# A change to a kernel

A Trainium2 kernel in raw Bass. Each change is traced through the code before it is run; then its result is given, and at the end why.

## The inputs

From the reference program:

~~~python
kernel_name = 'mk_flamingo_gated_d4_seqx_r4_ca3a4e'
~~~

The reference program's inputs, by name, type and shape:

~~~text
x: float32 [2, 1024, 256]
ctx_512: float32 [2, 64, 128]
g_xattn: float32 [4]
g_ffn: float32 [4]
L0_xattn_Wq: float32 [256, 1024]
L0_xattn_Wk: float32 [128, 1024]
L0_xattn_Wv: float32 [128, 1024]
L0_xattn_Wo: float32 [1024, 256]
L0_xattn_bo: float32 [256]
L0_ffn_Wr: float32 [256, 8]
L0_ffn_W1: float32 [8, 256, 1024]
L0_ffn_W2: float32 [8, 1024, 256]
L1_xattn_Wq: float32 [256, 256]
L1_xattn_bq: float32 [256]
L1_xattn_Wk: float32 [128, 256]
L1_xattn_bk: float32 [256]
L1_xattn_Wv: float32 [128, 256]
L1_xattn_bv: float32 [256]
L1_ffn_base_W: float32 [256, 256]
L1_ffn_base_b: float32 [256]
L1_ffn_disc_mu: float32 [8, 256]
L1_ffn_disc_sigma: float32 [8, 256]
L1_ffn_down_W: float32 [8, 256, 64]
L1_ffn_down_b: float32 [8, 64]
L1_ffn_up_W: float32 [8, 64, 256]
L1_ffn_up_b: float32 [8, 256]
L1_ffn_conv_W: float32 [8, 256, 256]
L1_ffn_conv_b: float32 [8, 256]
L2_xattn_Wq: float32 [256, 256]
L2_xattn_Wkv: float32 [512, 128]
L2_xattn_Wo: float32 [256, 256]
L2_ffn_U1: float32 [256, 64]
L2_ffn_V1: float32 [64, 1024]
L2_ffn_b1: float32 [1024]
L2_ffn_U2: float32 [1024, 64]
L2_ffn_V2: float32 [64, 256]
L2_ffn_b2: float32 [256]
L3_xattn_ln1_g: float32 [256]
L3_xattn_ln1_b: float32 [256]
L3_xattn_ln2_g: float32 [256]
L3_xattn_ln2_b: float32 [256]
L3_xattn_a1_wq: float32 [16, 256, 32]
L3_xattn_a1_wk: float32 [16, 256, 32]
L3_xattn_a1_wv: float32 [16, 256, 32]
L3_xattn_a1_li1_w: float32 [512, 256]
L3_xattn_a1_li1_b: float32 [256]
L3_xattn_a1_lnx_g: float32 [256]
L3_xattn_a1_lnx_b: float32 [256]
L3_xattn_a1_lny_g: float32 [256]
L3_xattn_a1_lny_b: float32 [256]
L3_xattn_a1_ln3_g: float32 [256]
L3_xattn_a1_ln3_b: float32 [256]
L3_xattn_a1_li2_w: float32 [256, 1024]
L3_xattn_a1_li2_b: float32 [1024]
L3_xattn_a1_li3_w: float32 [1024, 256]
L3_xattn_a1_li3_b: float32 [256]
L3_xattn_a2_wq: float32 [16, 256, 32]
L3_xattn_a2_wk: float32 [16, 128, 32]
L3_xattn_a2_wv: float32 [16, 128, 32]
L3_xattn_a2_li1_w: float32 [512, 256]
L3_xattn_a2_li1_b: float32 [256]
L3_xattn_a2_lnx_g: float32 [256]
L3_xattn_a2_lnx_b: float32 [256]
L3_xattn_a2_lny_g: float32 [128]
L3_xattn_a2_lny_b: float32 [128]
L3_xattn_a2_ln3_g: float32 [256]
L3_xattn_a2_ln3_b: float32 [256]
L3_xattn_a2_li2_w: float32 [256, 1024]
L3_xattn_a2_li2_b: float32 [1024]
L3_xattn_a2_li3_w: float32 [1024, 256]
L3_xattn_a2_li3_b: float32 [256]
L3_ffn_ln_gamma: float32 [256]
L3_ffn_ln_beta: float32 [256]
L3_ffn_router_w: float32 [256, 8]
L3_ffn_gate_up_w: float32 [8, 256, 2048]
L3_ffn_down_w: float32 [8, 1024, 256]
L3_ffn_shared_gate_up_w: float32 [256, 512]
L3_ffn_shared_down_w: float32 [256, 256]
~~~

## The kernel

This version passes the check below. Parts that the changes do not touch are left out, as marked.

~~~python
from contextlib import ExitStack
import concourse.bass as bass
from concourse import mybir
F32 = mybir.dt.float32
I32 = mybir.dt.int32
BF16 = mybir.dt.bfloat16
ALU = mybir.AluOpType
ACT = mybir.ActivationFunctionType
AX_X = mybir.AxisListType.X
P = 128
D = 256
DC = D // P
B = 2
T = 2048
TILES = T // P
PAIRS = TILES // 2
TOK = T // B
KEYS = 64
# ... lines 19 to 22 left out
PAIR = 2 * P
# ... lines 24 to 29 left out
    def sem(name):
        taken.append(nc.alloc_semaphore(f"{stage}_{name}"))
        return taken[-1]
# ... lines 33 to 36 left out
def make_core(nc, ctx):
    def sb(name, shape, dtype=F32):
        return ctx.enter_context(nc.sbuf_tensor(name, shape, dtype))
    return {
        "nc": nc,
        "x": sb("x_tokens", [P, TILES, D]),
        "xt": sb("x_features", [P, DC, T]),
        "xn": sb("xn_tokens", [P, TILES, D]),
# ... lines 45 to 47 left out
        "ctx_t": sb("ctx_t", [P, B * KEYS]),
        "ctx_norm_t": sb("ctx_norm_t", [P, B * KEYS]),
        "areas": [sb(f"weights{n}", [P, words]) for n, words in enumerate(AREA_WORDS)],
        "ps": ctx.enter_context(nc.psum_tensor("banks", [P, 8, 512], F32)),
# ... lines 52 to 73 left out
def tiles_of(tensor):
    return lambda i: tensor[:, i, :]
# ... lines 76 to 93 left out
        last = eng.tensor_tensor(y, t, y, ALU.mult)
# ... lines 95 to 110 left out
def layer_norm(core, ctx, sem, name, on_vector=False):
    nc, ps = core["nc"], core["ps"]
    def sb(part, shape):
        return ctx.enter_context(nc.sbuf_tensor(f"{name}_{part}", shape, F32))
# ... lines 115 to 127 left out
        last = nc.vector.bn_aggr(mv[:, p, 1, :], stats[:, p, 1, :])
# ... lines 129 to 156 left out
    def store(act, j, dsts, bank=7):
        act.wait_ge(turned, j + 1)
        for dst, gamma, beta in dsts:
            if gamma is None:
                last = nc.scalar.activation(dst[:, :, PAIR * j:PAIR * (j + 1)],
                                            ps[:, bank, :].rearrange("p (c n) -> p c n", c=DC), ACT.Copy)
            else:
                for c in range(DC):
                    last = nc.scalar.activation(
                        dst[:, c, PAIR * j:PAIR * (j + 1)], ps[:, bank, c * PAIR:(c + 1) * PAIR],
                        ACT.Identity, bias=beta[:, c:c + 1], scale=gamma[:, c:c + 1])
        last.then_inc(stored, 1)
    return measure, root, normalise, turn, store, stored
def opening(core, a, ctx, sem):
    nc, ps = core["nc"], core["ps"]
    def sb(name, shape):
        return ctx.enter_context(nc.sbuf_tensor(f"open_{name}", shape, F32))
# ... lines 174 to 187 left out
    def scalar(act):
# ... lines 189 to 200 left out
        for j in range(PAIRS):
            act.wait_ge(x_turned, j + 1)
            nc.scalar.activation(core["xt"][:, :, PAIR * j:PAIR * (j + 1)],
                                 ps[:, 6 + j % 2, :].rearrange("p (c n) -> p c n", c=DC), ACT.Copy).then_inc(x_stored, 1)
    def gpsimd(pool):
        nc.gpsimd.memset(core["ident"][:, :], 0.0).then_inc(ident_zero, 1)
        pool.wait_ge(ident_zero, 1)
        nc.gpsimd.affine_select(out=core["ident"][:, :], in_=core["ident"][:, :], compare_op=ALU.not_equal,
                                fill=1.0, base=0, pattern=[[-1, P]], channel_multiplier=1).then_inc(ident_made, 1)
    def vector(dve):
# ... lines 211 to 227 left out
        for i in range(TILES):
            nc.vector.tensor_scalar(core["xn"][:, i, :], core["x"][:, i, :], mv[:, i, 0:1], rs[:, i:i + 1],
                                    ALU.subtract, ALU.mult).then_inc(x_normalised, 1)
        dve.wait_ge(gates_made, 1)
    def tensor(pe):
# ... lines 233 to 237 left out
        for j in range(PAIRS):
# ... lines 239 to 241 left out
            for c in range(DC):
                for u in range(2):
                    last = nc.tensor.transpose(ps[:, 6 + j % 2, c * PAIR + u * P:c * PAIR + (u + 1) * P],
                                               core["xn"][:, 2 * j + u, c * P:(c + 1) * P], core["ident"][:, :])
# ... lines 246 to 248 left out
    return {"sync": sync, "scalar": scalar, "gpsimd": gpsimd, "vector": vector, "tensor": tensor}
def stage_attention(core, a, name, width, scale, plan, following, source, out_tile, gate, bias,
                    norm_out, context, opens=False):
    nc, ps = core["nc"], core["ps"]
    HEADS = 16
# ... lines 254 to 259 stand in the diff
        _, weights_in, weights_total, (finish, bias_row, gb) = plan
        wq_t, wo, turns, wk, wv = finish(sb)
        sem, clear_semaphores = named_semaphores(nc, name)
        w_turned, w_stored = sem("w_turned"), sem("w_stored")
        mask_set, mask_made = sem("mask_set"), sem("mask_made")
        kv_ready, kv_stored, blocks_made = sem("kv_ready"), sem("kv_stored"), sem("blocks_made")
        fold_ready, fold_stored = sem("fold_ready"), sem("fold_stored")
        bias_made, bias_added = sem("bias_made"), sem("bias_added")
# ... lines 268 to 279 stand in the diff
        pt = sb("pt", [P, 2, HK])
        gamma, beta = (gb[:, 0, :], gb[:, 1, :]) if norm_out else (None, None)
        folds = []
        for c in range(chunks):
            for b in range(B):
                for dc in range(DC):
# ... lines 286 to 292 stand in the diff
        before = opening(core, a, ctx, sem) if opens else {}
        with nc.Block() as block:
            @block.sync
            def _(sp):
                if opens:
# ... lines 298 to 301 left out
            def _(pool):
                if opens:
                    before["gpsimd"](pool)
                nc.gpsimd.memset(mask[:, :], 1.0).then_inc(mask_set, 1)
                pool.wait_ge(mask_set, 1)
                nc.gpsimd.affine_select(out=mask[:, :], in_=mask[:, :], compare_op=ALU.is_ge, fill=0.0, base=0,
                                        pattern=[[-width, per]], channel_multiplier=1).then_inc(mask_set, 1)
                pool.wait_ge(mask_set, 2)
# ... lines 310 to 315 stand in the diff
                    if bias:
                        for u in range(2):
                            i = 2 * j + u
                            last = nc.gpsimd.tensor_tensor(out_tile(i), source(i), bias_row[:, :], ALU.add)
                        last.then_inc(bias_added, 1)
# ... lines 321 to 324 left out
            def _(pe):
# ... lines 326 to 328 left out
                for n, (srcs, _) in enumerate(turns):
                    if n >= 2:
                        pe.wait_ge(w_stored, n - 1)
                    for q, src in enumerate(srcs):
                        last = nc.tensor.transpose(ps[:, n % 2, q * P:(q + 1) * P], src, core["ident"][:, :])
                    last.then_inc(w_turned, 1)
                pe.wait_ge(w_stored, len(turns))
# ... lines 336 to 345 stand in the diff
                        if c + 1 < chunks:
                            keys_values(c + 1)
                        pe.wait_ge(blocks_made, c + 1)
                    if n >= 4:
                        pe.wait_ge(fold_stored, n - 3)
# ... lines 351 to 357 stand in the diff
                            pe.wait_ge(centred, i - 1)
                        for h in range(2):
                            for dc in range(DC):
                                last = nc.tensor.matmul(ps[:, 2 * (i % 2) + h, :], core["xt"][:, dc, i * P:(i + 1) * P],
                                                        fold_q[:, b, dc, h * 512:(h + 1) * 512],
                                                        start=(dc == 0), stop=(dc == DC - 1))
                        last.then_inc(scores_ready, 1)
                    if 1 <= i <= TILES:
                        k = i - 1
                        pe.wait_ge(probs_ready, k + 1)
                        if k >= 1:
                            pe.wait_ge(probs_stored, k)
                        for c in range(HK // P):
                            last = nc.tensor.transpose(ps[:, 4 + c // 4, (c % 4) * P:(c % 4 + 1) * P],
# ... lines 372 to 380 stand in the diff
                            pe.wait_ge(out_added, k)
                        for c in range(HK // P):
                            last = nc.tensor.matmul(ps[:, 6, 0:D],
                                                    pt[:, k % 2, c * P:(c + 1) * P],
                                                    fold_v[:, k // (TILES // B), c, :],
                                                    start=(c == 0), stop=(c == HK // P - 1))
                        last.then_inc(out_ready, 1)
            @block.scalar
            def _(act):
                if opens:
                    before["scalar"](act)
                for n, (srcs, dst) in enumerate(turns):
                    act.wait_ge(w_turned, n + 1)
# ... lines 394 to 400 stand in the diff
                    if n % per_chunk == 0 and c + 1 < chunks:
# ... lines 402 to 408 stand in the diff
                    if 1 <= i <= TILES:
# ... lines 410 to 420 stand in the diff
                    before["vector"](dve)
                dve.wait_ge(weights_in, weights_total)
                if not bias:
                    pass
                elif gate is None:
# ... lines 426 to 444 stand in the diff
                        nc.vector.tensor_reduce(sm[:, k % 2, :], ex[:, k % 2], AX_X, ALU.add)
                        dve.drain()
                        nc.vector.reciprocal(sm[:, k % 2, :], sm[:, k % 2, :])
                        dve.drain()
                        nc.vector.tensor_tensor(ex[:, k % 2], ex[:, k % 2],
                                                sm[:, k % 2, :].unsqueeze(2).to_broadcast([P, HEADS, KEYS]),
                                                ALU.mult).then_inc(probs_ready, 1)
                    if i < TILES:
                        dve.wait_ge(scores_ready, i + 1)
                        scores = ps[:, 2 * (i % 2):2 * (i % 2) + 2, :].rearrange("p a (h k) -> p (a h) k", k=KEYS)
                        nc.vector.tensor_reduce(mx[:, i % 2, :], scores, AX_X, ALU.max)
                        dve.drain()
                        if i >= 2:
                            dve.wait_ge(probs_turned, i - 1)
# ... lines 459 to 468 stand in the diff
                        out = ps[:, 6, 0:D]
                        if gate is None:
                            nc.vector.tensor_tensor(out_tile(k), out, out_tile(k), ALU.add).then_inc(out_added, 1)
                        else:
                            nc.vector.scalar_tensor_tensor(out_tile(k), out, gate, out_tile(k), ALU.mult,
                                                           ALU.add).then_inc(out_added, 1)
                        if k % 2 == 1:
                            dve.drain()
                            norm_measure(dve, k // 2, out_tile)
        clear_semaphores()
def attention_weights(a, layout, bias, norm_out):
    def make(carve):
# ... lines 481 to 484 left out
        if norm_out:
            loads = loads + [(gb[:, k, :], columns(a[n])) for k, n in enumerate(norm_out)]
        return loads, (finish, bias_row, gb)
    return make
def layout_l0(a):
    def layout(carve):
        wq, wk, wv, wo = carve([P, DC, 1024]), carve([P, 1024]), carve([P, 1024]), carve([P, 8, D])
        loads = [(wq[:, :, :], a["L0_xattn_Wq"].rearrange("(c p) n -> p c n", p=P)),
                 (wk[:, :], a["L0_xattn_Wk"]), (wv[:, :], a["L0_xattn_Wv"]),
                 (wo[:, :, :], a["L0_xattn_Wo"].rearrange("(c p) n -> p c n", p=P))]
        def finish(sb):
# ... lines 496 to 498 left out
            return wq_t, wo, turns, wk, wv
# ... lines 500 to 505 left out
def copy_bank(nc, dst, bank_ap):
    return nc.scalar.activation(dst, bank_ap, ACT.Copy)
def experts_weights(a, router, affine=None, shared=None):
    def make(carve):
        wr, gb, s1, s2 = carve([P, DC, E]), None, None, None
        loads = [(wr[:, :, :], a[router].rearrange("(c p) e -> p c e", p=P))]
        if affine:
            gb = carve([P, 2, DC])
            loads += [(gb[:, k, :], columns(a[n])) for k, n in enumerate(affine)]
# ... lines 515 to 520 left out
def stage_experts(core, a, name, *, top, rows_tiles, capacity, plan, following, w1, w2, swiglu, gate,
                  norm_behind=True):
    nc, ps = core["nc"], core["ps"]
# ... lines 524 to 526 left out
    xs = nc.dram_tensor(f"{name}_rows", [ROWS, D], F32, kind="Internal").ap()
    ys = nc.dram_tensor(f"{name}_results", [ROWS + P, D], F32, kind="Internal").ap()
    with ExitStack() as ctx:
        def sb(part, shape, dtype=F32):
            return ctx.enter_context(nc.sbuf_tensor(f"{name}_{part}", shape, dtype))
        sem, clear_semaphores = named_semaphores(nc, name)
# ... lines 533 to 543 left out
        out_ready, y_stored = sem("out_ready"), sem("y_stored")
        gathered, added = [sem(f"gathered{q}") for q in range(4)], sem("added")
        if norm_behind:
            norm_measure, norm_root, norm_normalise, norm_turn, norm_store, norm_stored = layer_norm(core, ctx, sem, name + "_norm", on_vector=True)
# ... lines 548 to 593 left out
        with nc.Block() as block:
            @block.sync
            def _(sp):
# ... lines 597 to 610 left out
                def load(jj, p):
# ... lines 612 to 617 left out
                    sp.wait_ge(out_ready, t - 1)
# ... lines 619 to 642 left out
            def _(pool):
# ... lines 644 to 646 left out
                nc.gpsimd.iota(iota_e[:, :], [[1, E]], base=0, channel_multiplier=0,
                               allow_small_or_imprecise_dtypes=True).then_inc(made, 1)
                nc.gpsimd.iota(iota_t[:, :], [[1, rows_tiles]], base=0, channel_multiplier=0,
                               allow_small_or_imprecise_dtypes=True).then_inc(made, 1)
                pool.wait_ge(made, 5)
                nc.gpsimd.affine_select(out=tri[:, :], in_=tri[:, :], compare_op=ALU.is_gt, fill=0.0, base=0,
                                        pattern=[[1, P]], channel_multiplier=-1).then_inc(made, 1)
                pool.wait_ge(zeroed, 16 * (zero_loads + 1))
                pool.wait_ge(slots_made, 1)
                for k in range(top):
                    for i in range(TILES):
                        pool.indirect_dma_start(xs, bass.IndirectOffsetOnAxis(ap=slot[:, k, i:i + 1], axis=0),
                                                core["xn"][:, i, :], None, bounds_check=ROWS - 1,
# ... lines 660 to 681 left out
            def _(pe):
                pe.wait_ge(weights_in, weights_total)
                for i in range(TILES):
                    for dc in range(DC):
                        last = nc.tensor.matmul(ps[:, 0, i * E:(i + 1) * E], core["xt"][:, dc, i * P:(i + 1) * P],
# ... lines 687 to 694 left out
                if shared:
                    for j in range(PAIRS + 1):
                        if j < PAIRS:
                            for f in range(SC):
# ... lines 699 to 701 left out
                                for h in range(2):
                                    for dc in range(DC):
                                        last = nc.tensor.matmul(
                                            ps[:, 1 + n % 2, h * PAIR:(h + 1) * PAIR],
                                            s1[:, dc, h * FS + f * P:h * FS + (f + 1) * P],
                                            core["xt"][:, dc, PAIR * j:PAIR * (j + 1)],
# ... lines 708 to 744 left out
                def output(jj, p):
# ... lines 746 to 755 left out
                    last.then_inc(out_ready, 1)
# ... lines 757 to 778 left out
                        norm_turn(pe, j, tiles_of(core["xn"]))
            @block.scalar
            def _(act):
# ... lines 782 to 800 left out
                def activate(jj, p):
                    t = 2 * jj + p
                    for f in range(FC):
# ... lines 804 to 806 left out
                        else:
                            act.wait_ge(hid_ready, FC * t + (f + 1))
                            if f == 0 and later(t):
                                act.wait_ge(out_ready, t - 1)
                            nc.scalar.activation(ht[:, p, f, :], ps[:, f % 4, 0:PAIR], ACT.Relu).then_inc(hid_stored, 1)
                def store_y(jj, p):
                    t = 2 * jj + p
                    act.wait_ge(out_ready, t + 1)
                    if later(t):
                        act.wait_ge(y_sent[p], 16 * jj)
                    copy_bank(nc, yt[:, p].rearrange("p u d -> p (u d)"), ps[:, 4 + p, :]).then_inc(y_stored, 1)
# ... lines 818 to 840 left out
            def _(dve):
# ... lines 842 to 966 left out
                if swiglu:
# ... lines 968 to 970 left out
                    def multiply(t, p, f):
                        dve.wait_ge(silued, FC * t + (f + 1))
                        if f == 0 and later(t):
                            dve.wait_ge(out_ready, t - 1)
# ... lines 975 to 1000 left out
def one_head_weights(a):
    def make(carve):
        wq, wq_t = carve([P, DC, D]), carve([P, DC, D])
        wk, wv = carve([P, D]), carve([P, D])
# ... lines 1005 to 1010 left out
def stage_one_head(core, a, plan, following):
    nc, ps = core["nc"], core["ps"]
    gate = core["gate_attn"][:, 1:2]
    BK = B * KEYS
    with ExitStack() as ctx:
        _, weights_in, weights_total, (wq, wq_t, wk, wv, bq, bk, bv) = plan
        def sb(part, shape):
            return ctx.enter_context(nc.sbuf_tensor(f"l1a_{part}", shape, F32))
        sem, clear_semaphores = named_semaphores(nc, "l1a")
        zeroed, w_ready, w_stored = sem("zeroed"), sem("w_ready"), sem("w_stored")
        kv_ready, kv_stored, fold_ready, fold_stored = sem("kv_ready"), sem("kv_stored"), sem("fold_ready"), sem("fold_stored")
        values_made = sem("values_made")
        scores_ready, centred, exped = sem("scores_ready"), sem("centred"), sem("exped")
        probs_ready, probs_turned, probs_stored = sem("probs_ready"), sem("probs_turned"), sem("probs_stored")
        out_ready, out_added = sem("out_ready"), sem("out_added")
        norm_measure, norm_root, norm_normalise, norm_turn, norm_store, norm_stored = layer_norm(core, ctx, sem, "l1a_norm", on_vector=True)
# ... lines 1027 to 1031 left out
        pt = sb("pt", [P, 2, PAIR])
# ... lines 1033 to 1035 left out
        with nc.Block() as block:
# ... lines 1037 to 1043 left out
            def _(pe):
# ... lines 1045 to 1053 left out
                nc.tensor.matmul(ps[:, 2, 0:D], core["ctx_t"][:, :], wv[:, :], start=True, stop=True).then_inc(kv_ready, 1)
                pe.wait_ge(w_stored, 1)
                pe.wait_ge(kv_stored, 1)
                pe.wait_ge(values_made, 1)
# ... lines 1058 to 1066 left out
                for j in range(PAIRS + 3):
# ... lines 1068 to 1079 left out
                    if 1 <= j <= PAIRS:
                        k = j - 1
                        pe.wait_ge(probs_ready, k + 1)
                        if k >= 1:
                            pe.wait_ge(probs_stored, k)
# ... lines 1085 to 1089 left out
                        norm_turn(pe, j - 3, tiles_of(core["xn"]))
                    if 2 <= j <= PAIRS + 1:
                        k = j - 2
                        pe.wait_ge(probs_stored, k + 1)
                        if k >= 2:
                            pe.wait_ge(out_added, k - 1)
# ... lines 1096 to 1098 left out
                        last.then_inc(out_ready, 1)
            @block.scalar
            def _(act):
                act.wait_ge(w_ready, 1)
                copy_bank(nc, wq_t[:, :, :].rearrange("p c d -> p (c d)"), ps[:, 0, :]).then_inc(w_stored, 1)
                act.wait_ge(kv_ready, 1)
# ... lines 1105 to 1109 left out
                copy_bank(nc, fold_q[:, :, :].rearrange("p c k -> p (c k)"), ps[:, 3, 0:DC * BK]).then_inc(fold_stored, 1)
                copy_bank(nc, score_bias[:, :], ps[:, 4, 0:BK]).then_inc(fold_stored, 1)
                for j in range(PAIRS + 3):
# ... lines 1113 to 1115 left out
                    if 1 <= j <= PAIRS:
                        k = j - 1
                        act.wait_ge(probs_turned, k + 1)
                        if k >= 2:
                            act.wait_ge(out_ready, k - 1)
                        copy_bank(nc, pt[:, k % 2, :], ps[:, 4, 0:PAIR]).then_inc(probs_stored, 1)
# ... lines 1122 to 1124 left out
            def _(dve):
                dve.wait_ge(weights_in, weights_total)
                nc.vector.tensor_copy(bq_wide[:, :, :], bq[:, :].unsqueeze(2).to_broadcast([P, DC, P]))
                dve.wait_ge(kv_ready, 1)
                nc.vector.tensor_tensor(values[:, :], ps[:, 2, 0:D], bv[:, :], ALU.add).then_inc(values_made, 1)
                dve.wait_ge(fold_stored, 2)
                dve.wait_ge(zeroed, 1)
                for j in range(PAIRS + 3):
# ... lines 1133 to 1154 left out
                    if 2 <= j <= PAIRS + 1:
                        k = j - 2
                        dve.wait_ge(out_ready, k + 1)
                        x2 = pair_of(core["x"], k)
                        nc.vector.scalar_tensor_tensor(x2, ps[:, 5 + k % 2, :], gate, x2, ALU.mult,
                                                       ALU.add).then_inc(out_added, 1)
# ... lines 1161 to 1164 left out
def adapter_weights(a):
    R = 64
    def make(carve):
        base = carve([P, DC, D])
# ... lines 1169 to 1177 left out
def stage_adapter(core, a, plan, following):
    nc, ps = core["nc"], core["ps"]
    gate = core["gate_ffn"][:, 1:2]
    R = 64
    with ExitStack() as ctx:
        _, weights_in, weights_total, (base, base_row, mu, sigma, down_b, up_b, conv_b) = plan
        def sb(part, shape, dtype=F32):
            return ctx.enter_context(nc.sbuf_tensor(f"l1f_{part}", shape, dtype))
        sem, clear_semaphores = named_semaphores(nc, "l1f")
# ... lines 1187 to 1192 left out
        hid_ready, hid_stored, out_ready, out_added = sem("hid_ready"), sem("hid_stored"), sem("out_ready"), sem("out_added")
        norm_measure, norm_root, norm_normalise, norm_turn, norm_store, norm_stored = layer_norm(core, ctx, sem, "l1f_norm", on_vector=True)
# ... lines 1195 to 1245 left out
        with nc.Block() as block:
# ... lines 1247 to 1276 left out
            def _(pe):
# ... lines 1278 to 1306 left out
                for j in range(PAIRS + 3):
# ... lines 1308 to 1316 left out
                    if 1 <= j <= PAIRS:
                        k = j - 1
                        pe.wait_ge(hid_stored, k + 1)
                        if k >= 2:
                            pe.wait_ge(out_added, k - 1)
# ... lines 1322 to 1325 left out
                                nc.tensor.matmul(out, core["xt"][:, dc, i * P:(i + 1) * P], base_t[:, dc, :],
                                                 start=(dc == 0), stop=False)
                            last = nc.tensor.matmul(out, ht[:, k % 2, u * P:(u + 1) * P], fold[:, k // (PAIRS // B), :],
                                                    start=False, stop=True)
                        last.then_inc(out_ready, 1)
                    if j >= 3:
                        norm_turn(pe, j - 3, tiles_of(core["xn"]))
            @block.scalar
            def _(act):
# ... lines 1335 to 1339 left out
                nc.scalar.activation(junk[:, 0:1], core["xt"][:, 0, 0:1], ACT.Copy).then_inc(squares_made, 1)
                act.wait_ge(inv_turned, 1)
                copy_bank(nc, inv_t[:, :, :, :].rearrange("p k c e -> p (k c e)"), ps[:, 2, 0:3 * DC * E]).then_inc(means_wide, 1)
                act.wait_ge(hot_turned, 1)
                copy_bank(nc, hot_t[:, :, :].rearrange("e b n -> e (b n)"), ps[0:E, 2, 0:B * P]).then_inc(hot_stored, 1)
# ... lines 1345 to 1353 left out
                for j in range(PAIRS + 3):
                    if j < PAIRS:
                        act.wait_ge(hid_ready, j + 1)
                        if j >= 2:
                            act.wait_ge(out_ready, j - 1)
# ... lines 1359 to 1363 left out
            def _(dve):
# ... lines 1365 to 1410 left out
                for j in range(PAIRS + 3):
                    if 2 <= j <= PAIRS + 1:
                        k = j - 2
                        dve.wait_ge(out_ready, k + 1)
                        dve.wait_ge(bias_added, k + 1)
                        x2 = pair_of(core["x"], k)
                        nc.vector.scalar_tensor_tensor(x2, ps[:, 4 + k % 2, :], gate, x2, ALU.mult,
                                                       ALU.add).then_inc(out_added, 1)
# ... lines 1419 to 1422 left out
def layout_l2(a):
    def layout(carve):
# ... lines 1425 to 1428 left out
        def finish(sb):
            wkv_t, wo = sb("wkv_t", [P, 2, D]), sb("wo", [P, DC, D])
# ... lines 1431 to 1436 left out
def low_rank_weights(a):
    R = 64
# ... lines 1439 to 1447 left out
def stage_low_rank(core, a, plan, following):
    nc, ps = core["nc"], core["ps"]
    gate = core["gate_ffn"][:, 2:3]
    R = 64
    with ExitStack() as ctx:
        _, weights_in, weights_total, (u1, v1, u2, v2, b1, b2) = plan
        def sb(part, shape):
            return ctx.enter_context(nc.sbuf_tensor(f"l2f_{part}", shape, F32))
        sem, clear_semaphores = named_semaphores(nc, "l2f")
        zeroed, bias_made, bias_added = sem("zeroed"), sem("bias_made"), sem("bias_added")
        p_ready, p_stored, hid_ready, hid_stored = sem("p_ready"), sem("p_stored"), sem("hid_ready"), sem("hid_stored")
        q_ready, q_stored, out_ready, out_added = sem("q_ready"), sem("q_stored"), sem("out_ready"), sem("out_added")
        norm_measure, norm_root, norm_normalise, norm_turn, norm_store, norm_stored = layer_norm(core, ctx, sem, "l2f_norm", on_vector=True)
# ... lines 1461 to 1463 left out
        with nc.Block() as block:
# ... lines 1465 to 1481 left out
            def _(pe):
# ... lines 1483 to 1488 left out
                        last = nc.tensor.matmul(ps[:, 6 + j % 2, 0:PAIR], u1[:, dc, :], core["xt"][:, dc, PAIR * j:PAIR * (j + 1)],
                                                start=(dc == 0), stop=(dc == DC - 1))
# ... lines 1491 to 1499 left out
                def output(k):
                    pe.wait_ge(q_stored, k + 1)
                    if k >= 1:
                        pe.wait_ge(out_added, k)
# ... lines 1504 to 1506 left out
                    last.then_inc(out_ready, 1)
# ... lines 1508 to 1524 left out
            def _(act):
                act.wait_ge(weights_in, weights_total)
                def store_p(j):
# ... lines 1528 to 1530 left out
                    copy_bank(nc, pr[:, j % 2, :], ps[:, 6 + j % 2, 0:PAIR]).then_inc(p_stored, 1)
                store_p(0)
                for j in range(PAIRS + 1):
# ... lines 1534 to 1543 left out
                    if 1 <= j <= PAIRS:
                        k = j - 1
                        act.wait_ge(q_ready, k + 1)
                        if k >= 2:
                            act.wait_ge(out_ready, k - 1)
                        copy_bank(nc, qr[:, k % 2, :], ps[:, 4, 0:PAIR]).then_inc(q_stored, 1)
            @block.vector
            def _(dve):
                dve.wait_ge(weights_in, weights_total)
                nc.vector.tensor_scalar(b2[:, :], b2[:, :], gate, None, ALU.mult).then_inc(bias_made, 1)
                for j in range(PAIRS):
                    dve.wait_ge(out_ready, j + 1)
                    dve.wait_ge(bias_added, j + 1)
                    x2 = pair_of(core["x"], j)
                    nc.vector.scalar_tensor_tensor(x2, ps[:, 5, :], gate, x2, ALU.mult, ALU.add).then_inc(out_added, 1)
# ... lines 1559 to 1566 left out
KC = TOK // P
def self_attention_scratch(nc):
    def dram(name, shape, dtype):
        return nc.dram_tensor(name, shape, dtype, kind="Internal").ap()
# ... lines 1571 to 1574 left out
def self_project_weights(a):
    HD = L3_HEADS * L3_WIDTH
    def make(carve):
        wq, wk, wv = carve([P, DC, HD]), carve([P, DC, HD]), carve([P, DC, HD])
# ... lines 1579 to 1587 left out
def stage_self_project(core, a, x1, scratch, plan, following):
    nc, ps = core["nc"], core["ps"]
    q_k_parts, v_scratch, out_scratch = scratch
    HD = L3_HEADS * L3_WIDTH
    BANKS = HD // PAIR
    with ExitStack() as ctx:
        _, weights_in, weights_total, (wq, wk, wv, ln1, gb) = plan
        def sb(part, shape, dtype=F32):
            return ctx.enter_context(nc.sbuf_tensor(f"l3p_{part}", shape, dtype))
        sem, clear_semaphores = named_semaphores(nc, "l3p")
# ... lines 1598 to 1607 left out
        with nc.Block() as block:
# ... lines 1609 to 1641 left out
                        norm2_turn(pe, j, tiles_of(core["xn"]))
# ... lines 1643 to 1665 left out
            def _(act):
# ... lines 1667 to 1674 left out
                def mid(k, m):
                    act.wait_ge(rest_made, 2 * BANKS * k + m + 1)
                    copy_bank(nc, parts[:, k % 2, 1, m, :], rest[:, m, :]).then_inc(mid_made, 1)
                for j in range(PAIRS + 1):
                    if j < PAIRS:
                        norm2_store(act, j, [(core["xt"], gb[:, 0, :], gb[:, 1, :]), (yt, gb[:, 2, :], gb[:, 3, :])])
                    if j >= 1:
# ... lines 1682 to 1687 left out
                        for u in range(2):
                            act.wait_ge(v_ready, 2 * k + u + 1)
                            copy_bank(nc, vs[:, k % 2, u, :], ps[:, 4 + u, :]).then_inc(v_stored, 1)
# ... lines 1691 to 1703 left out
                    norm1_measure(dve, j, tiles_of(core["xn"]))
                    norm1_normalise(dve, j, tiles_of(core["xn"]), tiles_of(x1))
                    affine_rows(nc, dve, x1[:, 2 * j:2 * j + 2, :], ln1)
                    norm2_measure(dve, j, tiles_of(x1))
                    norm2_normalise(dve, j, tiles_of(x1), tiles_of(core["xn"]))
# ... lines 1709 to 1724 left out
def stage_self_attention(core, scratch, following):
    nc, ps = core["nc"], core["ps"]
    q_k_parts, v_scratch, out_scratch = scratch
    R, W = GROUP, L3_WIDTH
    RING = 8
    TURN = 5
    STORE = TURN
    OUT = TURN + R + 1
# ... lines 1733 to 1749 left out
    with ExitStack() as ctx:
        def sb(part, shape, dtype=F32):
            return ctx.enter_context(nc.sbuf_tensor(f"l3s_{part}", shape, dtype))
# ... lines 1753 to 1756 left out
        pt = sb("pt", [P, 2, R, KC, P])
# ... lines 1758 to 1771 left out
        with nc.Fori(0, ENTRIES // 2) as jj:
# ... lines 1773 to 1775 left out
            out_ready, out_stored = sem("out_ready"), sem("out_stored")
            out_sent = sem("out_sent")
            with nc.Block() as block:
                @block.sync
                def _(sp):
                    load(sp, 2 * jj + 1, 1)
                    sp.wait_ge(out_ready, KC)
# ... lines 1783 to 1789 left out
                def _(pool):
                    for v in range(2 * UNITS):
# ... lines 1792 to 1796 left out
                        nc.gpsimd.affine_select(out=ex[v % RING][:, si * P:(si + 1) * P], in_=ex[v % RING][:, si * P:(si + 1) * P],
                                                compare_op=ALU.is_gt, fill=0.0, base=0, pattern=[[1, P]],
                                                channel_multiplier=-1).then_inc(masked, 1)
                @block.tensor
                def _(pe):
# ... lines 1802 to 1828 left out
                    def output(w, q):
                        p, si = w // KC, ORDER[w % KC]
                        chunks = [c for c in range(si, KC) if (c - si) % R == q]
# ... lines 1832 to 1843 left out
                        if chunks and chunks[-1] == ends_at(si):
                            last.then_inc(out_ready, 1)
# ... lines 1846 to 1856 left out
                def store_turned(eng, op, v, side):
# ... lines 1858 to 1860 left out
                    for g, (u, c0, size) in enumerate(groups):
# ... lines 1862 to 1865 left out
                        if w >= 2:
                            eng.wait_ge(out_ready, w - 1)
# ... lines 1868 to 1875 left out
                def _(act):
                    for v in range(2 * UNITS + OUT):
# ... lines 1878 to 1886 left out
                        if v >= OUT and (v - OUT) % R == R - 1:
                            w = (v - OUT) // R
                            act.wait_ge(out_ready, w + 1)
# ... lines 1890 to 1920 left out
def stage_self_out(core, a, x1, xo, scratch, plan, following):
    nc, ps = core["nc"], core["ps"]
    q_k_parts, v_scratch, out_scratch = scratch
    G = GROUPS
    with ExitStack() as ctx:
        _, weights_in, weights_total, (w, bias_row, gb) = plan
        def sb(part, shape):
            return ctx.enter_context(nc.sbuf_tensor(f"l3o_{part}", shape, F32))
        sem, clear_semaphores = named_semaphores(nc, "l3o")
        bias_added, out_ready, out_added = sem("bias_added"), sem("out_ready"), sem("out_added")
        heads_in = [sem(f"heads_in{j}") for j in range(PAIRS)]
        norm_measure, norm_root, norm_normalise, norm_turn, norm_store, norm_stored = layer_norm(core, ctx, sem, "l3o_norm", on_vector=True)
        heads = sb("heads", [P, 4, G, PAIR])
        def xo_tile(i):
            return xo[:, i, :]
        with nc.Block() as block:
            @block.sync
            def _(sp):
                for j in range(PAIRS):
                    b, at = j // (PAIRS // B), (j % (PAIRS // B)) * PAIR
                    if j >= 4:
                        sp.wait_ge(out_ready, j - 3)
# ... lines 1943 to 1954 left out
            def _(pe):
                pe.wait_ge(weights_in, weights_total)
                for j in range(PAIRS + 2):
                    if j < PAIRS:
                        pe.wait_ge(heads_in[j], 16)
                        if j >= 2:
                            pe.wait_ge(out_added, j - 1)
# ... lines 1962 to 1965 left out
                        last.then_inc(out_ready, 1)
                    if j >= 2:
                        norm_turn(pe, j - 2, tiles_of(core["xn"]))
# ... lines 1969 to 1974 left out
            def _(dve):
                for j in range(PAIRS):
                    dve.wait_ge(out_ready, j + 1)
                    dve.wait_ge(bias_added, j + 1)
                    x2 = pair_of(xo, j)
                    nc.vector.tensor_tensor(x2, ps[:, j % 2, :], x2, ALU.add).then_inc(out_added, 1)
                    dve.drain()
                    norm_measure(dve, j, xo_tile)
                    norm_normalise(dve, j, xo_tile, tiles_of(core["xn"]))
# ... lines 1984 to 1999 left out
def stage_mlp(core, x1, xo, second, plan, following):
    nc, ps = core["nc"], core["ps"]
    name = "l3m2" if second else "l3m1"
    gate = core["gate_attn"][:, 3:4]
    with ExitStack() as ctx:
        _, weights_in, weights_total, (w2, b2, w3, b3, gb, ln2) = plan
        def sb(part, shape):
            return ctx.enter_context(nc.sbuf_tensor(f"{name}_{part}", shape, F32))
        sem, clear_semaphores = named_semaphores(nc, name)
        summed, hid_ready, hid_stored = sem("summed"), sem("hid_ready"), sem("hid_stored")
        out_ready, out_added = sem("out_ready"), sem("out_added")
# ... lines 2011 to 2016 left out
        with nc.Block() as block:
# ... lines 2018 to 2033 left out
            def _(pe):
                pe.wait_ge(weights_in, weights_total)
                for j in range(PAIRS + 3):
# ... lines 2037 to 2047 left out
                        norm2_turn(pe, j - 3, tiles_of(core["xn"]))
                    if 1 <= j <= PAIRS:
                        k = j - 1
                        pe.wait_ge(hid_stored, FC * (k + 1))
                        if k >= 2:
                            pe.wait_ge(out_added, k - 1)
# ... lines 2054 to 2057 left out
                        last.then_inc(out_ready, 1)
            @block.scalar
            def _(act):
                act.wait_ge(weights_in, weights_total)
                for j in range(PAIRS + 3):
                    if j < PAIRS:
                        for f in range(FC):
                            n = FC * j + f
                            act.wait_ge(hid_ready, n + 1)
                            if f == 0 and j >= 2:
                                act.wait_ge(out_ready, j - 1)
# ... lines 2069 to 2073 left out
            def _(dve):
                dve.wait_ge(weights_in, weights_total)
                for j in range(PAIRS):
                    dve.wait_ge(out_ready, j + 1)
                    dve.wait_ge(summed, j + 1)
                    xo2 = pair_of(xo, j)
                    if second:
                        nc.vector.tensor_tensor(xo2, ps[:, 4 + j % 2, :], xo2, ALU.add).then_inc(out_added, 1)
# ... lines 2082 to 2084 left out
                    else:
                        nc.vector.tensor_tensor(pair_of(x1, j), ps[:, 4 + j % 2, :], xo2, ALU.add).then_inc(out_added, 1)
# ... lines 2087 to 2094 left out
                    norm2_normalise(dve, j, middle, tiles_of(core["xn"]))
        clear_semaphores()
def layout_l3(a):
    def layout(carve):
        HD = L3_HEADS * L3_WIDTH
        wq, wk, wv, wo = carve([P, DC, HD]), carve([P, HD]), carve([P, HD]), carve([P, HD // P, D])
# ... lines 2101 to 2131 left out
        core = make_core(nc, ctx)
# ... lines 2133 to 2176 left out
def kernel(**inputs):
# ... lines 2178 to 2183 left out
    for name in _INS:
        array = _np.ascontiguousarray(inputs[name])
        arrays[f"in_{name}_dram"] = array
        args[name] = nc.dram_tensor(f"in_{name}_dram", array.shape, _mybir.dt.from_np(array.dtype),
                                    kind="ExternalInput").ap()
# ... lines 2189 to 2192 left out
~~~

## The check

Each version is built for the chip and then run in the instruction-level simulator with its race detector on. The run must end, and the outputs must be finite and agree with the reference within bounds. A version can fail by a data race, a semaphore race, a deadlock, NaN or inf, wrong values, a read of memory that it has not written, or a refusal by the build. The simulator fills memory that was never written with NaN and refuses most reads of bytes that still belong to an earlier tile.

## Change 1, to the kernel above

~~~diff
--- before.py
+++ after.py
@@ -254,6 +254,10 @@
     HK = HEADS * KEYS
     chunks = HEADS * width // P
     per = P // width
+    narrow = width < KEYS
+    OUT = 3 if narrow else 2
+    TURN = OUT + 3
+    kinds = 1 if narrow else 2
     with ExitStack() as ctx:
         def sb(part, shape):
             return ctx.enter_context(nc.sbuf_tensor(f"{name}_{part}", shape, F32))
@@ -268,12 +272,21 @@
         scores_ready, centred, exped = sem("scores_ready"), sem("centred"), sem("exped")
         probs_ready, probs_turned, probs_stored = sem("probs_ready"), sem("probs_turned"), sem("probs_stored")
         out_ready, out_added = sem("out_ready"), sem("out_added")
+        if narrow:
+            ctx_twice_made, values_ready, values_made = sem("ctx_twice_made"), sem("values_ready"), sem("values_made")
+            heads_ready, heads_stored = sem("heads_ready"), sem("heads_stored")
         norm_measure, norm_root, norm_normalise, norm_turn, norm_store, norm_stored = layer_norm(core, ctx, sem, name + "_norm")
         mask = sb("mask", [P, per])
         kv = sb("kv", [P, chunks, 2, B, KEYS])
-        blk = sb("blk", [P, 2, 2, B, per, KEYS])
+        blk = sb("blk", [P, 2, kinds, B, per, KEYS])
         fold_q = sb("fold_q", [P, B, DC, HK])
-        fold_v = sb("fold_v", [P, B, HK // P, D])
+        if narrow:
+            ctx_twice = sb("ctx_twice", [P, B, 2, KEYS])
+            half = sb("half", [P, 2])
+            v_blk = sb("v_blk", [P, B, HEADS, width])
+            heads = sb("heads", [P, 2, chunks, P])
+        else:
+            fold_v = sb("fold_v", [P, B, HK // P, D])
         ex = sb("ex", [P, 2, HEADS, KEYS])
         mx = sb("mx", [P, 2, HEADS])
         sm = sb("sm", [P, 2, HEADS])
@@ -286,7 +299,7 @@
                     folds.append((c, wq_t[:, c, dc * P:(dc + 1) * P],
                                   blk[:, c % 2, 0, b].rearrange("p h k -> p (h k)"), per * KEYS,
                                   fold_q[:, b, dc, c * per * KEYS:(c + 1) * per * KEYS]))
-                for m in range(per // 2):
+                for m in range(0 if narrow else per // 2):
                     folds.append((c, blk[:, c % 2, 1, b, 2 * m:2 * m + 2].rearrange("p h k -> p (h k)"),
                                   wo[:, c, :], D, fold_v[:, b, c * per // 2 + m, :]))
         per_chunk = len(folds) // chunks
@@ -310,6 +323,14 @@
                 nc.gpsimd.affine_select(out=mask[:, :], in_=mask[:, :], compare_op=ALU.is_ge, fill=0.0,
                                         base=width - 1, pattern=[[width, per]],
                                         channel_multiplier=-1).then_inc(mask_made, 1)
+                if narrow:
+                    pool.wait_ge(mask_made, 1)
+                    nc.gpsimd.memset(half[:, :], 1.0).then_inc(mask_made, 1)
+                    pool.wait_ge(mask_made, 2)
+                    nc.gpsimd.affine_select(out=half[:, 0:1], in_=half[:, 0:1], compare_op=ALU.is_ge, fill=0.0,
+                                            base=KEYS - 1, pattern=[[0, 1]], channel_multiplier=-1).then_inc(mask_made, 1)
+                    nc.gpsimd.affine_select(out=half[:, 1:2], in_=half[:, 1:2], compare_op=ALU.is_ge, fill=0.0,
+                                            base=-KEYS, pattern=[[0, 1]], channel_multiplier=1).then_inc(mask_made, 1)
                 if bias:
                     pool.wait_ge(bias_made, 1)
                 for j in range(PAIRS):
@@ -336,10 +357,10 @@
                 def keys_values(c):
                     if c >= 2:
                         pe.wait_ge(kv_stored, c - 1)
-                    nc.tensor.matmul(ps[:, c % 2, 0:P], wk[:, c * P:(c + 1) * P], context[:, :],
-                                     start=True, stop=True)
-                    nc.tensor.matmul(ps[:, c % 2, P:2 * P], wv[:, c * P:(c + 1) * P], context[:, :],
-                                     start=True, stop=True).then_inc(kv_ready, 1)
+                    for kind, w in enumerate((wk, wv)[:kinds]):
+                        last = nc.tensor.matmul(ps[:, c % 2, kind * P:(kind + 1) * P], w[:, c * P:(c + 1) * P],
+                                                context[:, :], start=True, stop=True)
+                    last.then_inc(kv_ready, 1)
                 keys_values(0)
                 for n, (c, lhs, rhs, cols, _) in enumerate(folds):
                     if n % per_chunk == 0:
@@ -351,7 +372,13 @@
                     nc.tensor.matmul(ps[:, 2 + n % 4, 0:cols], lhs, rhs, start=True,
                                      stop=True).then_inc(fold_ready, 1)
                 pe.wait_ge(fold_stored, len(folds))
-                for i in range(TILES + 5):
+                if narrow:
+                    pe.wait_ge(ctx_twice_made, 1)
+                    for b in range(B):
+                        nc.tensor.matmul(ps[:, 6 + b, 0:HEADS * width], ctx_twice[:, b].rearrange("p a k -> p (a k)"),
+                                         wv[:, :], start=True, stop=True).then_inc(values_ready, 1)
+                    pe.wait_ge(values_made, B)
+                for i in range(TILES + TURN):
                     if i < TILES:
                         b = i // (TILES // B)
                         if i >= 2:
@@ -372,9 +399,35 @@
                                                        ex[:, k % 2, 2 * c:2 * c + 2, :].rearrange("p h k -> p (h k)"),
                                                        core["ident"][:, :])
                         last.then_inc(probs_turned, 1)
-                    if i >= 5 and i % 2 == 1:
-                        norm_turn(pe, (i - 5) // 2, tiles_of(core["xn"]))
-                    if 2 <= i <= TILES + 1:
+                    if i >= TURN and (i - TURN) % 2 == 0:
+                        if narrow:
+                            pe.wait_ge(heads_stored, min(i - 2, TILES))
+                        norm_turn(pe, (i - TURN) // 2, tiles_of(core["xn"]))
+                    if narrow and 2 <= i <= TILES + 1:
+                        k = i - 2
+                        pe.wait_ge(probs_stored, k + 1)
+                        if k >= 1:
+                            pe.wait_ge(heads_stored, k)
+                            turned_pairs = (k - 3) // 2 + 1
+                            if turned_pairs >= 1:
+                                pe.wait_ge(norm_stored, min(turned_pairs, PAIRS))
+                        for c in range(HK // P):
+                            row = 2 * c * width
+                            last = nc.tensor.matmul(
+                                ps[row % P:row % P + 2 * width, 7, row // P * P:(row // P + 1) * P],
+                                v_blk[:, k // (TILES // B), 2 * c:2 * c + 2, :].rearrange("p h d -> p (h d)"),
+                                pt[:, k % 2, c * P:(c + 1) * P], start=True, stop=True)
+                        last.then_inc(heads_ready, 1)
+                    if narrow and 3 <= i <= TILES + 2:
+                        k = i - 3
+                        pe.wait_ge(heads_stored, k + 1)
+                        if k >= 1:
+                            pe.wait_ge(out_added, k)
+                        for c in range(chunks):
+                            last = nc.tensor.matmul(ps[:, 6, 0:D], heads[:, k % 2, c, :], wo[:, c, :],
+                                                    start=(c == 0), stop=(c == chunks - 1))
+                        last.then_inc(out_ready, 1)
+                    if not narrow and 2 <= i <= TILES + 1:
                         k = i - 2
                         pe.wait_ge(probs_stored, k + 1)
                         if k >= 1:
@@ -394,7 +447,7 @@
                     nc.scalar.activation(dst, ps[:, n % 2, 0:P * len(srcs)], ACT.Copy).then_inc(w_stored, 1)
                 def store_kv(c):
                     act.wait_ge(kv_ready, c + 1)
-                    nc.scalar.activation(kv[:, c].rearrange("p a b k -> p (a b k)"), ps[:, c % 2, 0:2 * P],
+                    nc.scalar.activation(kv[:, c, 0:kinds].rearrange("p a b k -> p (a b k)"), ps[:, c % 2, 0:kinds * P],
                                          ACT.Copy).then_inc(kv_stored, 1)
                 store_kv(0)
                 for n, (c, _, _, cols, dst) in enumerate(folds):
@@ -402,7 +455,7 @@
                         store_kv(c + 1)
                     act.wait_ge(fold_ready, n + 1)
                     nc.scalar.activation(dst, ps[:, 2 + n % 4, 0:cols], ACT.Copy).then_inc(fold_stored, 1)
-                for i in range(TILES + 5):
+                for i in range(TILES + TURN):
                     if i < TILES:
                         act.wait_ge(centred, i + 1)
                         nc.scalar.activation(ex[:, i % 2], ex[:, i % 2], ACT.Exp, scale=scale).then_inc(exped, 1)
@@ -410,11 +463,17 @@
                         k = i - 1
                         act.wait_ge(probs_turned, k + 1)
                         if k >= 2:
-                            act.wait_ge(out_ready, k - 1)
+                            act.wait_ge(heads_ready if narrow else out_ready, k - 1)
                         nc.scalar.activation(pt[:, k % 2, :], ps[:, 4:6, :].rearrange("p a n -> p (a n)"),
                                              ACT.Copy).then_inc(probs_stored, 1)
-                    if i >= 5 and i % 2 == 1:
-                        norm_store(act, (i - 5) // 2, [(core["xt"], gamma, beta)])
+                    if narrow and 2 <= i <= TILES + 1:
+                        k = i - 2
+                        act.wait_ge(heads_ready, k + 1)
+                        if k >= 2:
+                            act.wait_ge(out_ready, k - 1)
+                        copy_bank(nc, heads[:, k % 2].rearrange("p c n -> p (c n)"), ps[:, 7, 0:HEADS * width]).then_inc(heads_stored, 1)
+                    if i >= TURN and (i - TURN) % 2 == 0:
+                        norm_store(act, (i - TURN) // 2, [(core["xt"], gamma, beta)])
             @block.vector
             def _(dve):
                 if opens:
@@ -426,19 +485,31 @@
                     nc.vector.tensor_copy(bias_row[:, 0:1], bias_row[:, 0:1]).then_inc(bias_made, 1)
                 else:
                     nc.vector.tensor_scalar(bias_row[:, :], bias_row[:, :], gate, None, ALU.mult).then_inc(bias_made, 1)
+                if narrow:
+                    nc.vector.tensor_copy(ctx_twice[:, :, :, :], context[:, :].rearrange("p (b k) -> p b k", b=B)
+                                          .unsqueeze(2).to_broadcast([P, B, 2, KEYS])).then_inc(ctx_twice_made, 1)
                 dve.wait_ge(mask_made, 1)
                 for c in range(chunks):
                     dve.wait_ge(kv_stored, c + 1)
                     if c >= 2:
                         dve.wait_ge(fold_ready, per_chunk * (c - 1))
-                    for kind in range(2):
+                    for kind in range(kinds):
                         for b in range(B):
                             last = nc.vector.tensor_tensor(
                                 blk[:, c % 2, kind, b],
                                 kv[:, c, kind, b, :].unsqueeze(1).to_broadcast([P, per, KEYS]),
                                 mask[:, :].unsqueeze(2).to_broadcast([P, per, KEYS]), ALU.mult)
                     last.then_inc(blocks_made, 1)
-                for i in range(TILES + 3):
+                if narrow:
+                    dve.wait_ge(mask_made, 4)
+                    for b in range(B):
+                        dve.wait_ge(values_ready, b + 1)
+                        nc.vector.tensor_tensor(
+                            v_blk[:, b].rearrange("p (m e) d -> p m e d", e=2),
+                            ps[:, 6 + b, 0:HEADS * width].rearrange("p (m e d) -> p m e d", e=2, d=width),
+                            half[:, :].unsqueeze(1).unsqueeze(3).to_broadcast([P, HEADS // 2, 2, width]),
+                            ALU.mult).then_inc(values_made, 1)
+                for i in range(TILES + OUT + 2):
                     if 1 <= i <= TILES:
                         k = i - 1
                         dve.wait_ge(exped, k + 1)
@@ -459,10 +530,10 @@
                         nc.vector.tensor_tensor(ex[:, i % 2], scores,
                                                 mx[:, i % 2, :].unsqueeze(2).to_broadcast([P, HEADS, KEYS]),
                                                 ALU.subtract).then_inc(centred, 1)
-                    if i >= 4 and i % 2 == 0:
-                        norm_normalise(dve, (i - 4) // 2, out_tile, tiles_of(core["xn"]))
-                    if 2 <= i <= TILES + 1:
-                        k = i - 2
+                    if i >= OUT + 2 and (i - OUT) % 2 == 0:
+                        norm_normalise(dve, (i - OUT - 2) // 2, out_tile, tiles_of(core["xn"]))
+                    if OUT <= i < TILES + OUT:
+                        k = i - OUT
                         dve.wait_ge(out_ready, k + 1)
                         if bias:
                             dve.wait_ge(bias_added, k // 2 + 1)
~~~

### Trace

1. The hunks in order.
- Constants: adds `narrow`, `OUT` (3 or 2), `TURN = OUT + 3` and `kinds` (1 or 2).
- Allocation: adds semaphores for the narrow path. `blk` takes `kinds`. `fold_v` is replaced by `ctx_twice`, `half`, `v_blk` and `heads` when narrow.
- Folds: the V folds are dropped when narrow.
- Pool: `half` is filled, and `mask_made` goes up to 4.
- PE: `keys_values` loops over kinds, and value matmuls go into banks 6 and 7.
- PE main loop: the range becomes `TILES + TURN`, `norm_turn` moves, and a heads matmul into bank 7 and an output matmul into bank 6 are added.
- Scalar: the `kv` copy is sized by kinds, the `pt` wait changes to `heads_ready`, the heads copy is added, and `norm_store` moves.
- Vector: builds `ctx_twice` and `v_blk`, and shifts the loop by `OUT`.

2. Is the narrow path taken by any stage? `layout_l0` has Wq of 1024 columns for 16 heads, so width is 64 and narrow is false there. `layout_l2` gives `wo` the shape `[P, DC, D]`, which is read as `wo[:, c, :]` over `chunks`. That makes `chunks` 2, HEADS*width 256 and width 16, so narrow is true. The call lines are left out, but these shapes fix the width. At width 16, per = 8, OUT = 3 and TURN = 6.

3. Wide path: OUT = 2, TURN = 5, kinds = 2. `(i - 5) % 2 == 0` with i >= 5 is the old odd test. The vector range is TILES + 4 against the old TILES + 3. The normalise condition is i >= 4 and even, and the last old trip was i = 18. The new trip i = 19 is odd, and the output branch stops at i < 18, so it emits nothing. The wide path is unchanged.

4. `half`: the memset increments `mask_made` to 2. The pool waits for 2, and then two affine_selects write disjoint columns, reaching 4. Column 0 keeps p <= 63 and column 1 keeps p >= 64. The vector engine waits for 4 before reading. The earlier wait for 1 is met only by the first mask increment, because the memset follows the pool's own wait for 1. This closes.

5. Values: does `ctx_twice` have a writer before PE reads it? The vector engine writes it and increments `ctx_twice_made`, and PE waits for 1. The stationary operand is [128, 128] with columns (a, k), and the moving operand is `wv` with 256 columns, so the output is 256 fp32 within one bank. The `v_blk` multiply has one PSUM input (bank 6+b) and `half` in SBUF. That satisfies the Trainium skill's PSUM page, which allows one tensor input from PSUM on VectorE. While PE writes bank 7 for b = 1, the vector engine may read bank 6, which is a different bank. PE waits `values_made` for 2 before the loop.

6. Are the heads matmul's partitions legal? row = 32c for c = 0..7, so the start partitions are 0, 32, 64, 96 and then the same again at column 128, with 32 partitions each. The Trainium skill's TensorE page lists column tiles at exactly these starts. Each matmul stands alone with start and stop, so a cleared bit in the bank harms nothing. `heads` is copied from 256 columns into [chunks, P], also 256. Feature h*16+d lands at partition (32c + e*16 + d) % 128, which matches `wo` by chunk.

7. Slots: `pt[k%2]` is rewritten after `heads_ready >= k-1`, meaning heads k-2 have been read. `heads[k%2]` is rewritten after `out_ready >= k-1`, so output k-2 is done. Bank 6 is rewritten after `out_added >= k`. Bank 7 before heads k has `heads_stored >= k`. Before `norm_turn`, the wait is `heads_stored >= min(i-2, 16)`. At trip i = 6 heads 0..3 have been issued, so 4 is exact.

8. The remaining use of bank 7 is heads k written after a `norm_turn` whose result the scalar engine must first copy. The line is `turned_pairs = (k - 3) // 2 + 1`, with `pe.wait_ge(norm_stored, min(turned_pairs, PAIRS))` if it is at least 1. Does the count match the turns issued by then?
- PE trip is i = k + 2. Turns happen under `i >= TURN and (i - TURN) % 2 == 0`, at i = 6, 8, 10 and on.
- k = 1, i = 3: (-2)//2 + 1 = 0, no wait. k = 2, i = 4: (-1)//2 + 1 = 0, no wait.
- k = 3, i = 5: 0//2 + 1 = 1, so PE waits `norm_stored >= 1`. Turns issued by trip 5: none.
- k = 4, i = 6: 1//2 + 1 = 1, and the turn at i = 6 precedes it, so this matches.
- k = 5, i = 7: 2, with one turn issued. k = 15, i = 17: 7, with six issued (i = 6..16).
Every odd k from 3 asks for one more than exists.

9. Can `norm_stored` reach 1 without PE passing trip 5? The printed increment is `last.then_inc(stored, 1)` in `store`, after `act.wait_ge(turned, j + 1)`. `norm_store(act, 0, ...)` is called at the scalar engine's trip i = 6. `turned` is the turn's count, and PE's first `norm_turn` call stands at its trip 6, after the blocked wait in its own stream. Parts of `layer_norm` are left out, but the printed roles place the store after PE's turn. PE instructions cannot pass that wait, so the cycle is PE trip 5, `norm_stored`, scalar store 0, `turned`, PE trip 6.

10. Could another engine break it? The vector engine reaches trip 6 and waits `out_ready >= 4`; PE trip 6 would issue output 3. At trip 5 PE has not issued heads 3, so the scalar engine also stops at its trip 5 on `heads_ready >= 4`, before even reaching `norm_store`. No printed line frees any of them.

11. Does anything fail earlier? On the narrow stage trips 0..4 run with the waits of steps 5 and 7. Allocation shrinks: `fold_v` was 16 KiB per partition at width 16, while `v_blk` is 2 KiB, `heads` 2 KiB and `ctx_twice` 1 KiB, and `blk` halves. The operand shapes have at most three free dimensions. No earlier fault appears.

12. Forecast: the wide stage runs as before, and the first narrow attention stage stops at PE trip i = 5, where PE waits for a store of a turn it has not yet issued. This is certain on every schedule and ranks first; no race or wrong value precedes it.

Verdict before the run: it deadlocks (chance of passing: 3 in 100).

### Result

The version deadlocked.

~~~text
DeadlockException: Deadlock detected!
simulate(): machine quiescent with 40 timeline(s) still parked — deadlock:
  core 0 I-4413: parked on SemWait { wait: SyncWait { sync_type: semaphore, id: 136, ant_name: Some("l2a_l2a_norm_measured"), wait_mode: sem_ge_imm, wait_value: Some(2), wait_reg: None }, receive_overhead_ns: 35 }
  core 0 I-4763: parked on SemWait { wait: SyncWait { sync_type: semaphore, id: 140, ant_name: Some("l2a_l2a_norm_stored"), wait_mode: sem_ge_imm, wait_value: Some(1), wait_reg: None }, receive_overhead_ns: 29 }
  core 0 I-5233: parked on SemWait { wait: SyncWait { sync_type: semaphore, id: 134, ant_name: Some("l2a_heads_ready"), wait_mode: sem_ge_imm, wait_value: Some(4), wait_reg: None }, receive_overhead_ns: 4 }
[cut]
~~~

## Trying a fix

Steps 8 and 9 found it: I-4763, on `l2a_l2a_norm_stored` for 1, is PE at k = 3, before turn 0; I-5233, on `l2a_heads_ready` for 4, is the scalar engine. The count must be (k - 4) // 2 + 1, and each store must precede the heads copy that follows its turn.

~~~diff
--- before.py
+++ after.py
@@ -409,5 +409,5 @@
                         if k >= 1:
                             pe.wait_ge(heads_stored, k)
-                            turned_pairs = (k - 3) // 2 + 1
+                            turned_pairs = (k - 4) // 2 + 1
                             if turned_pairs >= 1:
                                 pe.wait_ge(norm_stored, min(turned_pairs, PAIRS))
@@ -467,4 +467,6 @@
                         nc.scalar.activation(pt[:, k % 2, :], ps[:, 4:6, :].rearrange("p a n -> p (a n)"),
                                              ACT.Copy).then_inc(probs_stored, 1)
+                    if i >= TURN and (i - TURN) % 2 == 0:
+                        norm_store(act, (i - TURN) // 2, [(core["xt"], gamma, beta)])
                     if narrow and 2 <= i <= TILES + 1:
                         k = i - 2
@@ -473,6 +475,4 @@
                             act.wait_ge(out_ready, k - 1)
                         copy_bank(nc, heads[:, k % 2].rearrange("p c n -> p (c n)"), ps[:, 7, 0:HEADS * width]).then_inc(heads_stored, 1)
-                    if i >= TURN and (i - TURN) % 2 == 0:
-                        norm_store(act, (i - TURN) // 2, [(core["xt"], gamma, beta)])
             @block.vector
             def _(dve):
~~~

For k = 3, 4, 5 and 15 the count is now 0, 1, 1 and 6, equal to the turns issued. The count alone would leave a second cycle at trip 6: heads 4 waits for store 0, which stood behind the copy of heads 4. With the store first, it needs only turn 0, which needs heads 3 stored at trip 5. The wide order is unchanged. The risk lies in left-out waits of `layer_norm` and in values never yet compared. Chance of passing: 86 in 100.

The patched version passed the check.

The run confirms that both hunks together complete every stage in the simulator; the patched version was not run on a chip. The patch cures the fault. The store hunk was not tested alone. "it needs only turn 0" is too narrow: store 0 also stands behind the `pt` copy for k = 5, which waits `probs_turned` >= 6. The even heads copies from k = 4 to 14 now stand behind a store, but this adds no dependency: PE already holds heads k for that store. `min(turned_pairs, PAIRS)` remains but never binds, as the count ends at 6.

## Why change 1 failed

The rule comes from the code: a wait must not stand ahead, on its own queue, of the instruction that leads to its increment, nor may the engine that raises it first wait for the work held back. Before the change, the printed loop wrote banks 0 to 6 and left bank 7 to the turns, so it needed no such wait. The Trainium skill's hang page names unsatisfiable semaphore waits as a cause of hangs, so a chip would stall too.

The trace in hindsight. Step 8 decided it, and its counts hold.

Step 10 is false in "The vector engine reaches trip 6 and waits `out_ready >= 4`". Output 2 stands after the blocked heads 3 in PE's trip 5, so `out_ready` stays at 2 and the vector queue parks at trip 5 on `out_ready` >= 3.

The trace missed the second cycle, at trip 6 between `norm_store` and the heads copy on the scalar queue; no run showed it alone, and the patched version does not have it.

Step 2 rested on left-out call lines and step 9 on left-out parts of `layer_norm`. The parked `l2a` waits settle that the narrow path ran and that the first store never came.

To carry over. When a loop gains a wait to protect a reused bank, compare its count, trip by trip, with the producers issued earlier on the same queue. Then check that the engine raising the semaphore does not itself wait first for the work being held back.
